# A change to a kernel

A Trainium2 kernel in raw Bass for eight cores. Each change is traced through the code before it is run; then its result is given, and at the end why.

## The inputs

From the reference program:

~~~python
kernel_name = 'mk_macaron_d1_jaxref_1024_1448ea'
def setup_inputs(seed: int = 0):
    np.random.seed(seed)
    _w = jnp.asarray
    def _L0_attn_setup():
        import jax, jax.numpy as jnp
        import numpy as np
        DIM = 1024
        DIM_HEAD = 128
        HEADS = 8
        DIM_INNER = DIM_HEAD * HEADS
        key = jax.random.key(seed)
        k_x, k_qkv, k_out = jax.random.split(key, 3)
        x = jax.random.normal(k_x, (2, 2048, DIM), dtype=jnp.float32)
        gamma = jnp.ones((DIM,), dtype=jnp.float32)
        w_qkv = jax.random.uniform(k_qkv, (DIM_INNER * 3, DIM), dtype=jnp.float32, minval=-1.0, maxval=1.0) / np.sqrt(DIM)
        w_out = jax.random.uniform(k_out, (DIM, DIM_INNER), dtype=jnp.float32, minval=-1.0, maxval=1.0) / np.sqrt(DIM_INNER)
        return {'x': x, 'gamma': gamma, 'w_qkv': w_qkv, 'w_out': w_out}
    _L0_attn_in = _L0_attn_setup()
    def _L0_ffn_setup():
        import jax, jax.numpy as jnp
        import numpy as np
        LORA_DIM = 16
        LORA_TOKEN_INDEX = 1
        B, S, D, H = (4, 2048, 1024, 4096)
        key = jax.random.key(seed)
        ks = jax.random.split(key, 6)
        x = jax.random.normal(ks[0], (B, S, D), dtype=jnp.float32)
        W1 = jax.random.normal(ks[1], (H, D), dtype=jnp.float32) * 0.02
        b1 = jnp.zeros((H,), dtype=jnp.float32)
        W2 = jax.random.normal(ks[2], (D, H), dtype=jnp.float32) * 0.02
        b2 = jnp.zeros((D,), dtype=jnp.float32)
        scale = jnp.asarray(0.001, dtype=jnp.float32)
        return {'x': x, 'W1': W1, 'b1': b1, 'W2': W2, 'b2': b2, 'scale': scale}
    _L0_ffn_in = _L0_ffn_setup()
    _d = {
        "L0_attn_x": _L0_attn_in["x"],
        "L0_attn_gamma": _L0_attn_in["gamma"],
        "L0_attn_w_qkv": _L0_attn_in["w_qkv"],
        "L0_attn_w_out": _L0_attn_in["w_out"],
        "L0_ffn_W1": _L0_ffn_in["W1"],
        "L0_ffn_b1": _L0_ffn_in["b1"],
        "L0_ffn_W2": _L0_ffn_in["W2"],
        "L0_ffn_b2": _L0_ffn_in["b2"],
        "L0_ffn_scale": _L0_ffn_in["scale"],
    }
    _x0 = _d["L0_attn_x"]
    _d["L0_attn_x"] = jax.random.normal(jax.random.fold_in(jax.random.key(seed), 1), (16, 2048, 1024), dtype=_x0.dtype)
    del _x0
    return _d
~~~

## The kernel

This version passes the check below. Parts that the changes do not touch are left out, as marked.

~~~python
import contextlib
import numpy as np
import ml_dtypes
import concourse.bass as bass
import concourse.mybir as mybir
F32 = mybir.dt.float32
BF16 = mybir.dt.bfloat16
AF = mybir.ActivationFunctionType
ALU = mybir.AluOpType
AX = mybir.AxisListType
bfnp = ml_dtypes.bfloat16
DM = 1024
S = 2048
BPC = 2
H = 4096
CC = 8
HC = 32
DH = 128
HEADS = 8
NHALF = 2
HPH = 4
SCALE_ATTN = DH ** -0.5
CUSH = 30.0
NT = 1024
LN_EPS = 1e-5
QO0, K0, V0 = 0, 5 * S, 8 * S
NSLAB = 24
SLABW = 4096
SM_B1, SM_GAM, SM_B2, SM_SCALE, SM_W = 0, HC, HC + CC, HC + 2 * CC, HC + 2 * CC + 1
def host_constants():
    c = {}
    c["ident_bf"] = np.eye(128, dtype=bfnp)
    j = np.arange(128)[None, :]
    k = np.arange(128)[:, None]
    c["tri_bf"] = np.where(j >= k, 1.0, 0.0).astype(bfnp)
    mask = np.zeros((128, 4), np.float32)
    for i in range(4):
        mask[32 * i, i] = 1.0
    c["mask_f32"] = mask
    return c
class Sig:
    def __init__(self, sem, step, known):
        self.sem, self.step, self.known = sem, step, known
        self.seen, self.n = {}, 0
    def up(self, key):
        self.n += self.step
        self.seen[key] = self.n
        return self.step
    def at(self, key):
        return self.known[key] if self.known is not None else 1
COMPUTE_SIGS = (
    "sum_mm", "sq_mm", "tr_mm", "even_mm", "h_mm", "w2_mm", "proj_mm", "nrm_mm", "s_mm", "rs_mm", "pv_mm", "op_mm",
# ... lines 53 to 56 left out
DMA_SIGS = ("ini", "late", "xp0", "xp1", "xp2", "xp3", "xr0", "xr1", "xr2", "xr3", "evw", "evq", "ev0", "ev1", "xs2", "fl0", "fl1", "wc0", "wc1", "wc2", "last") + tuple(
    f"xl{i}" for i in range(8)) + tuple(f"st{i}" for i in range(8))
def fresh(st, seq, ti):
    return ti == 0 and not (st == "f1" and seq > 0)
def quads(st, seq, ti):
    if fresh(st, seq, ti):
        return [(0, 0), (1, 0), (0, 1), (1, 1)] + [(q, nh) for q in range(2, 8) for nh in range(2)]
    return [(q, nh) for q in range(8) for nh in range(2)]
def chunk_steps(st, seq, ti, q, nh):
    if fresh(st, seq, ti) and q == 0 and (st == "f1" or nh == 1):
        return [(0, 1), (1, 2), (2, 3), (3, 4), (4, 5), (5, 6), (6, 8)]
    if fresh(st, seq, ti) and q == 1 and nh == 0:
        return [(0, 4), (4, 8)]
    return [(0, 8)]
def cold(st, seq, n0):
    return st == "f1" and seq == 0 and n0 < NT
def applied_by_pool(st, seq, n0, cc):
    return cold(st, seq, n0) and 4 <= cc < 7
def next_norms(st, seq, ti):
    if ti == 0:
        return (st, seq, NT), (st, seq, NT + 512)
    if st == "f1":
        return ("at", seq, 0), ("at", seq, 512)
    if seq + 1 < BPC:
        return ("f1", seq + 1, 0), ("f1", seq + 1, 512)
    return None
# ... lines 83 to 96 left out
USES = weight_uses()
USE_NO = {name: n for n, (name, _) in enumerate(USES)}
FEED = [n for n, (name, _) in enumerate(USES) if name[0] != "at"]
AHEAD = 3
UNITS = [(h, qb) for h in range(HEADS) for qb in range(4)]
def even_on_pe(n):
    kind, st, seq, ti, j = USES[n][0]
    return kind == "w1" and fresh(st, seq, ti) and j < 2
def even_bank(n):
    kind, st, seq, ti, j = USES[n][0]
    return ((5, 4) if st == "f1" else (4, 6))[j]
FIRST = [("v", 0, t) for t in range(8)]
FIRST += [(kind, h, nb) for kind in "qk" for h in range(2) for nb in range(2)]
FIRST += [("q", 0, 2), ("k", 0, 2), ("q", 1, 2), ("k", 1, 2)] + [("v", 0, t) for t in range(8, 12)]
FIRST += [("q", 0, 3), ("k", 0, 3)] + [("v", 0, t) for t in range(12, 16)]
LATER = [("q", 1, 3), ("k", 1, 3)]
LATER += [(kind, h, nb) for kind, h in (("q", 2), ("k", 2), ("q", 3), ("k", 3), ("q", 4), ("k", 4)) for nb in range(4)]
LATER += [("v", 1, t) for t in range(16)]
PART0 = [("p0", qb, oc) for qb in (2, 3) for oc in range(CC)]
for _h in range(5, HEADS):
    LATER += [(kind, _h, nb) for kind in "qk" for nb in range(4)]
    LATER += [PART0.pop(0) for _ in range((4, 4, 2)[_h - 5])]
LATER += PART0
HALVES = [(6, 6, 6, 6)] + [(6, 4, 5, 5)] * 5 + [(6, 5, 5, 2), (3, 3, 8, 8)]
TAIL = [(qb, oc) for oc in range(CC) for qb in (1, 2)] + [(3, oc) for oc in range(CC)]
def tail_on_pool(qb, oc):
    return qb == 2 or (qb == 3 and oc % 2 == 1)
def added(qb):
    return qb >= 2
class Order:
    def __init__(self):
        self.items, self.now, self.due, self.open, self.norm_at = [], 0.0, [], False, 0.0
    def settle(self):
        later, held = [], False
        for t, item in sorted(self.due, key=lambda d: d[0]):
            if t <= self.now and not (self.open and item[0] in ("norm", "bound")) and not (held and item[0] == "sq"):
                self.items.append(item)
            else:
                held = held or item[0] == "norm"
                later.append((t, item))
        self.due = later
    def hurry(self, ui):
        self.items += [item for t, item in sorted(self.due, key=lambda d: d[0])
                       if item[0] == "tail" and item[3] == ui]
        self.due = [d for d in self.due if not (d[1][0] == "tail" and d[1][3] == ui)]
    def add(self, item, time):
        self.items.append(item)
        self.now += time
        self.settle()
    def after(self, time, item):
        self.due.append((self.now + time, item))
    def half(self, kind, h, nb, half):
        self.open = half == 0
        if kind == "p0":
            self.open = False
            self.add(("p0", kind, h, nb, 1), 1.0)
            return
        self.add(("op" if kind == "op" else "proj", kind, h, nb, half), 1.0)
        if half == 1 and kind in "qk":
            t = max(1.5, self.norm_at + 0.1 - self.now)
            if h >= 2:
                self.after(t, ("sq", kind, h, nb))
            elif nb == 3:
                for i in range(4):
                    self.after(t, ("sq", kind, h, i))
            if nb == 3:
                self.after(t + 1.7, ("norm", kind, h))
                self.norm_at = self.now + t + 1.7
                if kind == "k":
                    for lag, what in ((4.5, "bound"), (6, "root"), (7.5, "shift")):
                        self.after(t + lag, (what, h))
def attn_order():
    o = Order()
    for group in FIRST:
        for half in range(2):
            o.half(*group, half)
    later = [group + (half,) for group in LATER for half in range(1 if group[0] == "p0" else 2)]
    later += [("op", 0, oc, half) for oc in range(CC) for half in range(2)]
    scored, g = [], 0
    for ui, (h, qb) in enumerate(UNITS):
        nkt = qb * 4 + 4
        todo = [(ui, kt) for kt in range(len([1 for u, _, _ in scored if u == ui]), nkt)]
        if ui + 1 < len(UNITS):
            todo += [(ui + 1, kt) for kt in range(AHEAD)]
        put = 0
        for kt in range(nkt):
            while todo and len(scored) <= AHEAD:
                u, k = todo.pop(0)
                o.add(("s",) + UNITS[u] + (k, g, u), 0.2)
                scored.append((u, k, g))
                g += 1
            u, k, gi = scored.pop(0)
            assert (u, k) == (ui, kt)
            o.add(("pv", h, qb, kt, gi, ui), 0.25)
            if kt == 1:
                o.hurry(ui - 1)
            if added(qb) and kt == 4 * qb + 1:
                o.items.append(("split", h, qb, ui))
            if kt % 4 == 3 and (kt >= 4 * qb or not added(qb)):
                o.add(("sum", h, qb, kt // 4, gi, ui), 0.25)
            while put < (HALVES[h][qb] * (kt + 1) + nkt - 1) // nkt:
                o.half(*later.pop(0))
                put += 1
        o.items.append(("tail", h, qb, ui))
        o.after(2.0, ("out", h, qb, ui))
    assert not later and not scored
    o.now += 100
    o.settle()
    return o.items
SCHED = attn_order()
S_BANK = (0, 1, 2)
SUM_OF = {i[4]: (i[5], i[3] // 4) for i in SCHED if i[0] == "pv"}
ADD_OF = {i[4]: i[4] + (i[3] == 0) for i in SCHED if i[0] == "pv" and added(i[2]) and i[3] < 4 * i[2]}
LAST_ADD = {i[5]: i[4] for i in SCHED if i[0] == "pv" and added(i[2]) and i[3] == 4 * i[2] - 1}
LAST_G = {i[5]: i[4] for i in SCHED if i[0] == "pv"}
LAST_OF = {}
for _item in SCHED:
    if _item[0] == "proj":
        LAST_OF[("qkv".index(_item[1]), _item[2] // (1 if _item[1] == "v" else 4))] = _item
LAST_PROJ = [i[1:4] for i in SCHED if i[0] == "proj"][-1]
def emit(tables):
    nc = bass.Bass("TRN2", target_bir_lowering=False)
    C = host_constants()
    xT = nc.dram_tensor("xT", [BPC, CC, 128, S], F32, kind="ExternalInput").ap()
    outT = nc.dram_tensor("outT", [BPC, CC, 128, S], F32, kind="ExternalOutput").ap()
    wall = nc.dram_tensor("wall", [NSLAB, 128, SLABW], F32, kind="ExternalInput").ap()
    smallh = nc.dram_tensor("smallh", [128, SM_W], F32, kind="ExternalInput").ap()
    evd = nc.dram_tensor("evd", [2, 2, 16, DM], BF16, kind="Internal").ap()
    consts = {k: nc.inline_tensor(v, name=k).ap() for k, v in C.items()}
    with contextlib.ExitStack() as ctx:
        def sb(name, shape, dtype):
            return ctx.enter_context(nc.sbuf_tensor(name, shape, dtype))
        R = sb("R", [128, CC * S], F32)
# ... lines 230 to 254 left out
        nrx = sb("nrx", [128, 4], F32)
        negm = sb("negm", [128, HEADS], F32)
        b1c = small[:, SM_B1:SM_B1 + HC]
        gamc = small[:, SM_GAM:SM_GAM + CC]
        scol = small[:, SM_SCALE:SM_SCALE + 1]
        F = [xn[:, 8192 + 4096 * i: 12288 + 4096 * i].bitcast(F32) for i in range(2)]
# ... lines 261 to 264 left out
        ps = [ctx.enter_context(nc.psum_tensor(f"ps{i}", [128, 512], F32)) for i in range(8)]
        p7b = ps[7][:, :].bitcast(BF16)
        g = {}
        for name in COMPUTE_SIGS:
            g[name] = Sig(ctx.enter_context(nc.semaphore(name=name)), 1, tables.get(name))
        for name in DMA_SIGS:
            g[name] = Sig(ctx.enter_context(nc.semaphore(name=name)), 16, tables.get(name))
        def rsl(cc, t0, w=512):
            return R[:, cc * S + t0: cc * S + t0 + w]
        def xsl(st, cc, n0, w=512):
            slot = (n0 // 512) if st == "at" else (n0 // 512) % 2
            c0 = slot * 4096 + cc * 512 + n0 % 512
            return xn[:, c0:c0 + w]
        def h_act(hc, nh):
            return arena[:, hc * NT + nh * 512: hc * NT + (nh + 1) * 512]
        def r_ready(e, st, seq, n0, cc):
            if st == "f1" and seq == 0:
                name = (f"xp{cc // 2}", f"xr{cc // 2}", "xs2", "xs2")[n0 // 512]
                e.wait_ge(g[name].sem, g[name].at((cc // 2, cc // 2, 7, 7)[n0 // 512]))
            elif st == "f1":
                for c in range(CC):
                    e.wait_ge(g[f"xl{c}"].sem, g[f"xl{c}"].at((seq, n0 // NT)))
            elif st == "at":
                e.wait_ge(g["res"].sem, g["res"].at((seq, "f1", cc, n0)))
            else:
# ... lines 290 to 296 left out
        def evicted(e, seq, kind, h, nb):
            name = evicter(kind, h)
            e.wait_ge(g[name].sem, g[name].at((seq, kind, h, nb)))
        def evicter(kind, h):
            return "proj_evd" if h >= (1 if kind == "v" else 2) else "proj_ev"
        def qcol(h, nb):
            return (QO0 + h * S if h < 5 else V0 + (h - 5) * S) + nb * 512
        def kcol(h, t0):
            return K0 + (h % 3) * S + t0
        def vcol(hh, kt):
            return V0 + hh * 4 * S + kt * 512
        def ln_places(st, n0):
            if n0 % NT == 0:
                return rstd if (st, n0) == ("f2", 0) else tB, tA, rstd, 6, 7
            return tC, tC, tC, 5, 4 if (st, n0) == ("at", 1536) else 7
        def four_squares(st, seq, n0):
            return n0 < NT and st != "at" and fresh(st, seq, 0)
        def sq_place(st, seq, n0, cc):
            if four_squares(st, seq, n0):
                return xn[:, 4096 + (cc % 4) * 512: 4608 + (cc % 4) * 512]
            return sqt[:, (cc % 2) * 512:(cc % 2 + 1) * 512]
        def pooled(st, seq, n0):
            return not (n0 < NT and st != "at" and fresh(st, seq, 0))
        def split_mean(st, seq, n0):
            return pooled(st, seq, n0) and not (st == "at" and n0 >= NT)
        def square_sum(st, n0):
            return evt[3] if (st, n0) == ("at", 1536) else evt[2]
        def pool_sum(st, seq, n0):
            return (st == "f2" and n0 < NT) or (cold(st, seq, n0) and n0 > 0)
        def even_place(n):
            return ps[even_bank(n)][:, :] if even_on_pe(n) else ev[n % 2]
        def lt_place(st, seq):
            return xn[0:16, 6144:7168] if fresh(st, seq, 0) else sqt[0:16, :]
        def odd_at(st, seq):
            return oddc[(2 * seq + (st == "f2")) % 2]
        def released(n):
# ... lines 333 to 340 left out
            if m == 3:
                return "op_mm", (seq, 3, CC - 1)
            half = [i[1:4] for i in SCHED if i[0] == "proj" and i[1] == "qkv"[m]
                    and i[2] // (1 if m == 2 else 4) == hh]
            return "proj_mm", (seq,) + half[-1]
        def attn_slab(e, name):
            n = USE_NO[name]
            e.wait_ge(g[f"wc{n % 3}"].sem, g[f"wc{n % 3}"].at(n))
            return wb[n % 3]
        def tensor_program(pe):
            freed = {}
            def bank_free(b):
                if b in freed:
                    name, key = freed[b]
                    pe.wait_ge(g[name].sem, g[name].at(key))
# ... lines 356 to 374 left out
            def ln_square(st, seq, n0, cc):
                k = (st, seq, n0)
                b = ln_places(st, n0)[4]
                if cc == 0:
                    bank_free(b)
                pe.wait_ge(g["sq"].sem, g["sq"].at((k, cc)))
                pe.matmul(ps[b][:, :], meanb[:, :], sq_place(st, seq, n0, cc), start=(cc == 0), stop=(cc == CC - 1)).then_inc(g["sq_mm"].sem, g["sq_mm"].up((k, cc)))
                freed[b] = ("var", k)
            def ln_four(st, seq, n0, half):
                k = (st, seq, n0)
                b = ln_places(st, n0)[4]
                if half == 0:
                    bank_free(b)
                pe.wait_ge(g["sqa"].sem, g["sqa"].at((k, 4 * half + 3)))
                pe.matmul(ps[b][:, :], meanb[:, :], sqt[:, 512:1024], start=(half == 0), stop=(half == 1)).then_inc(
                    g["sq_mm"].sem, g["sq_mm"].up((k, 4 * half + 3)))
                freed[b] = ("var", k)
            def turn_tokens(st, seq):
                pe.wait_ge(g["tok"].sem, g["tok"].at((st, seq)))
                bank_free(7)
                for cc in range(CC):
                    i = pe.transpose(p7b[0:16, cc * 128:(cc + 1) * 128], tk[:, cc * 16:(cc + 1) * 16], ident[:, :])
                i.then_inc(g["tr_mm"].sem, g["tr_mm"].up((st, seq)))
                freed[7] = ("lq_ev", (st, seq))
            def even_row(n):
                _, st, seq, ti, j = USES[n][0]
                pe.wait_ge(g["lt_ev"].sem, g["lt_ev"].at((st, seq)))
                bank_free(even_bank(n))
                pe.matmul(ps[even_bank(n)][:, :], ident[0:16, 0:1].broadcast_to([16, 128]),
                          lt_place(st, seq)[:, j * 512:(j + 1) * 512], start=True, stop=True).then_inc(g["even_mm"].sem, g["even_mm"].up(n))
                freed[even_bank(n)] = ("wbt", (n, 1))
# ... lines 406 to 426 left out
            def ffn(st, seq):
                f = (st, seq)
                for ti in range(2):
                    t0 = ti * NT
                    base = USE_NO[("w1", st, seq, ti, 0)]
                    for n, (q, nh) in enumerate(quads(st, seq, ti)):
# ... lines 433 to 438 left out
                        for c0, c1 in steps:
                            for i in range(4):
                                if c0 == 0:
                                    bank_free(i)
                                for cc in range(c0, c1):
                                    if i == 0 and cc % 4 == 0:
                                        pe.wait_ge(g["wbt"].sem, g["wbt"].at((use, cc // 4)))
                                    if i == 0 and len(steps) > 1:
                                        done = g["xnp" if applied_by_pool(st, seq, n0, cc) else "xnd"]
                                        pe.wait_ge(done.sem, done.at((st, seq, n0, cc)))
# ... lines 449 to 475 left out
            def start():
                for cc in range(CC):
                    ln_square("f1", 0, 0, cc)
                ln_mean("f1", 0, 0)
                pe.wait_ge(g["ini"].sem, g["ini"].at("all"))
                turn_tokens("f1", 0)
                even_row(0)
                even_row(1)
            def attn(seq):
                wo = {}
                def out_projection(qb, oc, b, f0, f1, first, last):
                    if oc == 0:
                        pe.wait_ge(g["oaev"].sem, g["oaev"].at((seq, (12 if f1 == HPH else 28) + qb)))
                    for f8 in range(f0, f1):
                        hh, fc = f8 // HPH, f8 % HPH
                        if hh not in wo:
                            wo[hh] = attn_slab(pe, ("at", seq, hh, 3))
                        o0 = qcol(f8, qb)
                        m = pe.matmul(ps[b][:, :], wo[hh][:, fc * 1024 + oc * 128: fc * 1024 + (oc + 1) * 128],
                                      arena[:, o0:o0 + 512], start=(first and f8 == f0), stop=(last and f8 == f1 - 1))
                    if last and f1 == HPH:
                        m.then_inc(g["op_mm"].sem, g["op_mm"].up((seq, "p0", qb, oc)))
                        freed[b] = ("resa", (seq, "p0", qb, oc))
                    elif last:
                        m.then_inc(g["op_mm"].sem, g["op_mm"].up((seq, qb, oc)))
                        freed[b] = ("ope" if tail_on_pool(qb, oc) else "resa", (seq, qb, oc))
                pe.wait_ge(g["late"].sem, g["late"].at("all"))
                turn, scoring, groups = 0, False, 0
                for item in SCHED:
                    what = item[0]
                    if what in ("proj", "op", "p0", "norm", "bound"):
                        rot = (6, 7) if scoring else (0, 1, 2)
                        b = rot[turn % len(rot)]
                    if what == "proj":
                        _, kind, h, nb, half = item
# ... lines 511 to 527 left out
                        if half == 1:
                            m.then_inc(g["proj_mm"].sem, g["proj_mm"].up((seq, kind, h, nb)))
                            freed[b] = (evicter(kind, h), (seq, kind, h, nb))
                            turn += 1
                    elif what == "op":
                        _, _, qb, oc, half = item
                        if half == 0:
                            bank_free(b)
                        out_projection(qb, oc, b, 4 * half, 4 * half + 4, half == 0, half == 1)
                        turn += half
                    elif what == "p0":
                        _, _, qb, oc, _ = item
                        bank_free(b)
                        out_projection(qb, oc, b, 0, HPH, True, True)
                        turn += 1
                    elif what == "norm":
                        _, kind, h = item
                        bank_free(b)
# ... lines 546 to 550 left out
                        turn += 1
                    elif what == "bound":
                        h = item[1]
                        bank_free(b)
# ... lines 555 to 558 left out
                        turn += 1
                    elif what == "s":
                        _, h, qb, kt, gi, ui = item
                        if not scoring:
                            scoring, turn = True, 0
                        w0 = 128 * max(0, kt - 4 * qb)
                        b = S_BANK[gi % 3]
                        bank_free(b)
                        if qb == 0 and kt == 0:
                            for kind in "qk":
                                evicted(pe, seq, kind, h, 3)
                            evicted(pe, seq, "v", h // 4, 15)
                        q0 = qcol(h, qb)
                        k0 = kcol(h, kt * 128)
                        pe.matmul(ps[b][:, w0:512], arena[:, k0:k0 + 128], arena[:, q0 + w0:q0 + 512],
                                  start=True, stop=True).then_inc(g["s_mm"].sem, g["s_mm"].up((seq, gi)))
                        freed[b] = ("exp", (seq, gi))
                    elif what == "pv":
                        _, h, qb, kt, gi, ui = item
                        w0 = 128 * max(0, kt - 4 * qb)
                        ob, p0 = 3 + ui % 2, (gi % 8) * 512
                        name = "mask" if kt >= 4 * qb else "exp"
                        pe.wait_ge(g[name].sem, g[name].at((seq, gi)))
                        if kt == 0:
                            bank_free(ob)
                        v0 = vcol(h // 4, kt) + (h % 4) * 128
                        pe.matmul(ps[ob][:, w0:512], arena[:, v0:v0 + 128], pb[:, p0 + w0:p0 + 512],
                                  start=(kt == 0), stop=(kt == 4 * qb + 3)).then_inc(
                            g["pv_mm"].sem, g["pv_mm"].up((seq, gi)))
                        freed[ob] = ("oaev", (seq, ui))
                    elif what == "sum":
                        _, h, qb, batch, gi, ui = item
                        if ui == len(UNITS) - 1:
                            for cc in range(4):
                                ln_square("f2", seq, 0, cc)
                        if batch == 0 or added(qb):
                            bank_free(5)
                        if added(qb):
                            pe.wait_ge(g["hi"].sem, g["hi"].at((seq, ui)))
                            pe.wait_ge(g["lo"].sem, g["lo"].at((seq, ui)))
                            pe.matmul(ps[5][:, :], onesb[:, :], hi, start=True, stop=False)
                            pe.matmul(ps[5][:, :], onesb[:, :], lo, start=False, stop=False)
                        for j in range(4):
                            kt = 4 * batch + j
                            w0 = 128 * max(0, kt - 4 * qb)
                            p0 = ((gi - 3 + j) % 8) * 512
                            m = pe.matmul(ps[5][:, w0:512], onesb[:, :], pb[:, p0 + w0:p0 + 512],
                                          start=(kt == 0), stop=(kt == 4 * qb + 3))
                        m.then_inc(g["rs_mm"].sem, g["rs_mm"].up((seq, ui, batch)))
                        freed[5] = ("take", (seq, ui))
                ln_mean("f2", seq, 0)
                for n, (qb, oc) in enumerate(TAIL):
                    bank_free(n % 4)
                    out_projection(qb, oc, n % 4, 0 if qb == 1 else HPH, HEADS, True, True)
                    for cc in {1: (4, 5), 2: (6, 7)}.get(n, ()):
                        ln_square("f2", seq, 0, cc)
# ... lines 615 to 630 left out
        def scalar_program(act):
            held = {}
            def free(name):
                for s, k in held.get(name, ()):
                    act.wait_ge(g[s].sem, g[s].at(k))
            def ln_square(st, seq, n0, cc):
                k = (st, seq, n0)
                r_ready(act, st, seq, n0, cc)
                slot = f"xq{cc % 4}" if four_squares(st, seq, n0) else f"sqt{cc % 2}"
                free(slot)
                act.activation(sq_place(st, seq, n0, cc), rsl(cc, n0), AF.Square).then_inc(g["sq"].sem, g["sq"].up((k, cc)))
                if not pooled(st, seq, n0) or cc % 4 == 3:
                    held[slot] = [("sq_mm", (k, cc))]
                else:
                    held[slot] = [("sqa", (k, max(cc, cc // 4 * 4 + 1)))]
            def ln_musq(st, seq, n0):
                k = (st, seq, n0)
                _, mus, _, b, _ = ln_places(st, n0)
                if mus is tA:
                    free("tA")
                act.wait_ge(g["sum_mm"].sem, g["sum_mm"].at(k))
                act.activation(mus[:, :], ps[b][:, :], AF.Square).then_inc(g["musq"].sem, g["musq"].up(k))
            def ln_rstd(st, seq, n0):
                k = (st, seq, n0)
                _, mus, dev, _, _ = ln_places(st, n0)
                if dev is rstd:
                    free("rstd")
                act.wait_ge(g["var"].sem, g["var"].at(k))
                act.activation(dev[:, :], mus[:, :], AF.Ln, bias=cols[:, 1:2] if st == "at" else cols[:, 0:1]).then_inc(
                    g["lnv"].sem, g["lnv"].up(k))
                act.wait_ge(g["lnv"].sem, g["lnv"].at(k))
                act.activation(dev[:, :], dev[:, :], AF.Exp, scale=-0.5).then_inc(g["rstd"].sem, g["rstd"].up(k))
                held["tA"] = [("xnd", (st, seq, n0, CC - 1))]
                held["rstd"] = [("xnd", (st, seq, n0, CC - 1))]
            def ln_squares(st, seq, n0, cc0=0, cc1=CC):
                for cc in range(cc0, cc1):
                    ln_square(st, seq, n0, cc)
            def tokens(st, seq):
# ... lines 669 to 680 left out
                act.dma_start(evd[par][0], lt).then_inc(g["evw"].sem, g["evw"].up((st, seq)))
                if not fresh(st, seq, 0):
                    act.wait_ge(g["evw"].sem, g["evw"].at((st, seq)))
                act.copy(sqt[0:16, :].rearrange("t (b s o) -> t b s o", b=2, s=4),
# ... lines 685 to 713 left out
            def mean_copy(st, seq, n0):
                act.copy(evt[n0 // 512][:, :], ps[ln_places(st, n0)[3]][:, :]).then_inc(
                    g["mcopy"].sem, g["mcopy"].up((st, seq, n0)))
# ... lines 717 to 762 left out
            def attn(seq):
                act.wait_ge(g["res"].sem, g["res"].at((seq, "f1", CC - 1, S - 512)))
                turn, scoring, groups = 0, False, 0
                for item in SCHED:
                    what = item[0]
                    if what == "s" and not scoring:
                        scoring, turn = True, 0
                    if what in ("norm", "bound", "p0") or (what == "op" and item[4] == 1):
                        turn += 1
                    if what == "proj" and item[4] == 1:
                        _, kind, h, nb, half = item
                        rot = (6, 7) if scoring else (0, 1, 2)
                        b = rot[turn % len(rot)]
                        turn += 1
                        if evicter(kind, h) == "proj_evd":
                            continue
                        act.wait_ge(g["proj_mm"].sem, g["proj_mm"].at((seq, kind, h, nb)))
                        if kind == "q":
                            i = act.mul(arena[:, qcol(h, nb):qcol(h, nb) + 512], ps[b][:, :], float(SCALE_ATTN))
                        elif kind == "k":
                            i = act.copy(arena[:, kcol(h, nb * 512):kcol(h, nb * 512) + 512], ps[b][:, :])
                        else:
                            i = act.copy(arena[:, vcol(h, nb):vcol(h, nb) + 512], ps[b][:, :])
                        i.then_inc(g["proj_ev"].sem, g["proj_ev"].up((seq, kind, h, nb)))
                        if groups == 2:
                            ln_musq("at", seq, 1536)
                        if groups == 5:
                            ln_rstd("at", seq, 1536)
                        groups += 1
                    elif what == "split" and item[3] == len(UNITS) - 1:
                        ln_squares("f2", seq, 0, 0, 4)
                    elif what == "tail":
                        _, h, qb, ui = item
                        rec = tA if ui % 2 == 0 else tB
                        if ui >= 2:
                            act.wait_ge(g["oaev"].sem, g["oaev"].at((seq, ui - 2)))
                        act.wait_ge(g["rs_mm"].sem, g["rs_mm"].at((seq, ui, qb)))
                        act.activation(rec[:, :], ps[5][:, :], AF.Ln).then_inc(g["take"].sem, g["take"].up((seq, ui)))
                        act.wait_ge(g["take"].sem, g["take"].at((seq, ui)))
                        act.activation(rec[:, :], rec[:, :], AF.Exp, scale=-1.0).then_inc(
                            g["recip"].sem, g["recip"].up((seq, ui)))
                    elif what == "root":
                        h = item[1]
                        act.wait_ge(g["nprod"].sem, g["nprod"].at((seq, h, 1)))
                        act.activation(nrx[:, 3:4], nrx[:, 2:3], AF.Ln, scale=float(DM * DM), bias=cols[:, 1:2]).then_inc(
                            g["nln"].sem, g["nln"].up((seq, h)))
                        act.wait_ge(g["nln"].sem, g["nln"].at((seq, h)))
                        act.activation(nrx[:, 3:4], nrx[:, 3:4], AF.Exp, scale=0.5).then_inc(
                            g["nsqrt"].sem, g["nsqrt"].up((seq, h)))
                    elif what == "s":
                        _, h, qb, kt, gi, ui = item
                        w0 = 128 * max(0, kt - 4 * qb)
# ... lines 815 to 817 left out
                        if gi >= 8:
                            if gi - 8 in ADD_OF:
                                act.wait_ge(g["rowacc"].sem, g["rowacc"].at((seq, ADD_OF[gi - 8])))
                                act.wait_ge(g["pv_mm"].sem, g["pv_mm"].at((seq, gi - 8)))
                            else:
# ... lines 823 to 833 left out
                for n, (qb, oc) in enumerate(TAIL):
                    if not tail_on_pool(qb, oc):
                        continue
                    i = copied.index((qb, oc))
# ... lines 838 to 853 left out
        def vector_program(dve):
            held = {}
            def free(name):
                for s, k in held.get(name, ()):
                    dve.wait_ge(g[s].sem, g[s].at(k))
            def ln_add(st, seq, n0, j):
                k = (st, seq, n0)
                t = ln_places(st, n0)[0]
                if j == 0 and st != "at":
                    r_ready(dve, st, seq, n0, 0)
                if j == 0 or st == "at" or cold(st, seq, n0):
                    r_ready(dve, st, seq, n0, j + 1)
                if j == 0:
# ... lines 867 to 876 left out
            def ln_sum(st, seq, n0):
                for j in range(7):
                    ln_add(st, seq, n0, j)
            def ln_var(st, seq, n0):
                k = (st, seq, n0)
                dve.wait_ge(g["musq"].sem, g["musq"].at(k))
                dve.wait_ge(g["sq_mm"].sem, g["sq_mm"].at((k, CC - 1)))
                _, mus, _, _, b = ln_places(st, n0)
                dve.tensor_sub(mus[:, :], ps[b][:, :], mus[:, :]).then_inc(g["var"].sem, g["var"].up(k))
            def ln_one(st, seq, n0, cc):
# ... lines 887 to 892 left out
                t = tB if cc % 2 == 0 else tA
                mine = [c for c in range(cc) if c % 2 == cc % 2 and not applied_by_pool(st, seq, n0, c)]
                if mine:
                    dve.wait_ge(g["xnd"].sem, g["xnd"].at((st, seq, n0, mine[-1])))
# ... lines 897 to 920 left out
            def ln_apply(st, seq, n0, c0=0):
                for cc in range(c0, CC):
                    if not applied_by_pool(st, seq, n0, cc):
                        ln_one(st, seq, n0, cc)
            def make(n, half):
# ... lines 926 to 944 left out
            def make_slab(n):
                make(n, 0)
                make(n, 1)
# ... lines 948 to 1003 left out
            def start():
                ln_sum("f1", 0, 0)
                ln_var("f1", 0, 0)
                first_tokens("f1", 0)
                ln_one("f1", 0, 0, 0)
                ln_one("f1", 0, 0, 1)
                make(0, 0)
                ln_one("f1", 0, 0, 2)
                ln_one("f1", 0, 0, 3)
                make(0, 1)
                ln_var("f1", 0, 512)
                ln_one("f1", 0, 0, 7)
            def attn(seq):
                def residual(key, qb, oc, b):
                    dve.wait_ge(g["op_mm"].sem, g["op_mm"].at(key))
                    if key == (seq, 3, oc):
                        dve.wait_ge(g["resa"].sem, g["resa"].at((seq, "p0", 3, oc)))
                    dve.tensor_add(rsl(oc, qb * 512), rsl(oc, qb * 512), ps[b][:, :]).then_inc(
                        g["resa"].sem, g["resa"].up(key))
# ... lines 1023 to 1030 left out
                for item in SCHED:
# ... lines 1032 to 1037 left out
                    if what == "proj" and item[4] == 1:
# ... lines 1039 to 1041 left out
                        if evicter(kind, h) == "proj_evd":
                            dve.wait_ge(g["proj_mm"].sem, g["proj_mm"].at((seq, kind, h, nb)))
                            if kind == "q" and h >= 5 and nb == 0:
                                dve.wait_ge(g["pv_mm"].sem, g["pv_mm"].at((seq, LAST_G[15])))
                            if kind == "k" and h >= 3 and nb == 0:
                                dve.wait_ge(g["pv_mm"].sem, g["pv_mm"].at((seq, LAST_G[4 * (h - 3) + 3])))
                            if kind == "q":
                                i = dve.tensor_scalar_mul(arena[:, qcol(h, nb):qcol(h, nb) + 512], ps[b][:, :],
# ... lines 1050 to 1091 left out
                    elif what == "shift":
                        h = item[1]
                        dve.wait_ge(g["nsqrt"].sem, g["nsqrt"].at((seq, h)))
                        if seq > 0:
                            dve.wait_ge(g["exp"].sem, g["exp"].at((seq - 1, LAST_G[31])))
                        dve.tensor_scalar(negm[:, h:h + 1], nrx[:, 3:4], -1.01, float(CUSH), ALU.mult,
                                          ALU.add).then_inc(g["nneg"].sem, g["nneg"].up((seq, h)))
                    elif what == "split":
                        _, h, qb, ui = item
                        dve.wait_ge(g["rowacc"].sem, g["rowacc"].at((seq, LAST_ADD[ui])))
                        if held.get("hi"):
                            dve.wait_ge(g["rs_mm"].sem, g["rs_mm"].at(held["hi"]))
# ... lines 1104 to 1107 left out
                    elif what == "out":
# ... lines 1109 to 1111 left out
                        dve.wait_ge(g["recip"].sem, g["recip"].at((seq, ui)))
                        dve.wait_ge(g["pv_mm"].sem, g["pv_mm"].at((seq, LAST_G[ui])))
                        dve.tensor_mul(arena[:, o0:o0 + 512], ps[3 + ui % 2][:, :], rec[:, :]).then_inc(
                            g["oaev"].sem, g["oaev"].up((seq, ui)))
# ... lines 1116 to 1137 left out
        def gpsimd_program(pool):
            held = {}
            def attn_load(n):
                sig, key = released(n - 3)
                pool.wait_ge(g[sig].sem, g[sig].at(key))
                ld = g[f"wc{n % 3}"]
                pool.dma_start(wb[n % 3][:, :], wall[USES[n][1]], max_dma_last_dim=4096).then_inc(ld.sem, ld.up(n))
            def ln_add(st, seq, n0, j):
# ... lines 1146 to 1150 left out
                if j == 0:
                    if st == "f2":
                        pool.wait_ge(g["nrm_mm"].sem, g["nrm_mm"].at((seq, "k", HEADS - 1)))
                    i = pool.tensor_add(t[:, :], rsl(0, n0), rsl(1, n0))
                else:
# ... lines 1156 to 1176 left out
            def start():
                cst = g["cst"]
                pool.memset(nrx[:, 0:4], 1.0).then_inc(cst.sem, cst.up("warm"))
                pool.memset(meanb[:, :], 1.0 / DM)
                pool.memset(meanf[:, :], 1.0 / DM)
                pool.memset(onesb[:, :], 1.0)
                pool.memset(cols[:, 0:1], LN_EPS)
                pool.memset(cols[:, 1:2], 1e-30).then_inc(cst.sem, cst.up("all"))
                for j in range(7):
                    ln_add("f1", 0, 512, j)
                ln_apply("f1", 0, 0)
                ln_apply("f1", 0, 512)
            def add_squares(k, c0, c1):
                s = square_sum(k[0], k[2])
                for cc in range(c0, c1):
# ... lines 1192 to 1196 left out
                    if cc % 4 == 1:
                        i = pool.tensor_add(s[:, :], sqt[:, 0:512], sqt[:, 512:1024])
                    elif cc % 4 == 2:
                        i = pool.tensor_add(s[:, :], s[:, :], sqt[:, 0:512])
                    else:
# ... lines 1202 to 1204 left out
            def split_sum(k):
                t = ln_places(k[0], k[2])[0]
                pool.wait_ge(g["add"].sem, g["add"].at((k, 6)))
                if held.get("split"):
                    pool.wait_ge(g["sum_mm"].sem, g["sum_mm"].at(held["split"]))
                pool.tensor_copy(shi, t[:, :]).then_inc(g["shi"].sem, g["shi"].up(k))
                pool.wait_ge(g["shi"].sem, g["shi"].at(k))
                pool.tensor_sub(slo, t[:, :], shi).then_inc(g["slo"].sem, g["slo"].up(k))
                held["split"] = k
            def f1(seq):
                first = USE_NO[("at", seq, 0, 2)]
# ... lines 1216 to 1234 left out
            def attn(seq):
                first = USE_NO[("at", seq, 0, 2)]
                slab_of = {("at", seq, hh, m): n for n, (name, _) in enumerate(USES) for hh in range(2) for m in range(4)
                           if name == ("at", seq, hh, m)}
                pool.wait_ge(g["late"].sem, g["late"].at("all"))
                for item in SCHED:
                    what = item[0]
                    if what == "proj":
                        _, kind, h, nb, half = item
                        m, hh = "qkv".index(kind), h // (1 if kind == "v" else 4)
                        n = slab_of[("at", seq, hh, m)] + 3
                        if LAST_OF[(m, hh)] == item and n < first + 8:
                            attn_load(n)
                    elif what == "s" and item[3] >= 4 * item[2]:
                        _, h, qb, kt, gi, ui = item
                        c0 = (gi % 8) * 512 + 128 * (kt - 4 * qb)
                        pool.wait_ge(g["exp"].sem, g["exp"].at((seq, gi)))
                        pool.tensor_mul(pb[:, c0:c0 + 128], pb[:, c0:c0 + 128], tri[:, :]).then_inc(
                            g["mask"].sem, g["mask"].up((seq, gi)))
                    elif what == "s" and added(item[2]) and item[3] > 0:
                        _, h, qb, kt, gi, ui = item
                        p1, p0 = (gi % 8) * 512, ((gi - 1) % 8) * 512
                        pool.wait_ge(g["exp"].sem, g["exp"].at((seq, gi)))
                        if kt == 1:
                            if held.get("rowsum"):
                                pool.wait_ge(g["lo"].sem, g["lo"].at(held["rowsum"]))
                            held["rowsum"] = (seq, ui)
                            i = pool.tensor_add(rowsum, pb[:, p0:p0 + 512], pb[:, p1:p1 + 512])
                        else:
                            pool.wait_ge(g["rowacc"].sem, g["rowacc"].at((seq, gi - 1)))
                            i = pool.tensor_add(rowsum, rowsum, pb[:, p1:p1 + 512])
                        i.then_inc(g["rowacc"].sem, g["rowacc"].up((seq, gi)))
                    elif what == "op" and item[4] == 0 and item[3] >= 2:
                        ln_add("f2", seq, 0, item[3] - 2)
                ln_add("f2", seq, 0, 6)
                for i, (qb, oc) in enumerate([t for t in TAIL if tail_on_pool(*t)]):
                    pool.wait_ge(g["ope"].sem, g["ope"].at((seq, qb, oc)))
                    pool.wait_ge(g["resa"].sem, g["resa"].at((seq, "p0", qb, oc)))
# ... lines 1273 to 1277 left out
            for seq in range(BPC):
                f1(seq)
                attn(seq)
                for ti in range(2):
# ... lines 1282 to 1285 left out
                    for oc in range(CC):
# ... lines 1287 to 1297 left out
                        for back in range(CC):
                            if seq + 1 < BPC and (back == oc - 1 or back == oc == CC - 1):
                                st, ld = g[f"st{back}"], g[f"xl{back}"]
                                pool.wait_ge(st.sem, st.at((seq, ti)))
# ... lines 1302 to 1306 left out
        def sync_program(sp):
            R3 = R[:, :].rearrange("p (cc s) -> p cc s", cc=CC)
            def x_block(blk):
                for c in range(4):
                    s = g[f"xr{c}" if blk else f"xp{c}"]
                    sp.dma_start(R3[:, 2 * c:2 * c + 2, blk * 512:(blk + 1) * 512],
                                 xT[0][2 * c:2 * c + 2, :, blk * 512:(blk + 1) * 512].rearrange(
                                     "c p s -> p c s")).then_inc(s.sem, s.up(c))
            def even_load(k, n):
# ... lines 1316 to 1320 left out
                sp.wait_ge(sig.sem, sig.at((st, seq)))
                before = [m for m in FEED[:k] if m % 2 == n % 2 and not even_on_pe(m)]
                if before:
                    sp.wait_ge(g["wbt"].sem, g["wbt"].at((before[-1], 1)))
# ... lines 1325 to 1329 left out
            for k, n in enumerate(FEED):
# ... lines 1331 to 1335 left out
                if 2 <= k < 2 + CC:
                    s = g["xs2"]
                    sp.dma_start(rsl(k - 2, NT, NT), xT[0][k - 2][:, NT:S]).then_inc(s.sem, s.up(k - 2))
                if not even_on_pe(n):
                    even_load(k, n)
                for half in range(2):
# ... lines 1342 to 1364 left out
def build():
    _, counts = emit({})
    nc, _ = emit(counts)
    return nc
def weight_slabs(w_qkv, w_out, w1, w2):
    f32 = np.float32
    out = np.empty((NSLAB, 128, SLABW), f32)
    out[0:8] = np.asarray(w1, f32).reshape(8, 512, CC, 128).transpose(0, 3, 2, 1).reshape(8, 128, SLABW)
    out[8:16] = np.asarray(w2, f32).reshape(CC, 128, 4, 8, 128).transpose(0, 4, 3, 2, 1).reshape(8, 128, SLABW)
    qkv = np.asarray(w_qkv, f32).reshape(3, 2, 512, CC, 128).transpose(1, 0, 4, 3, 2).reshape(2, 3, 128, SLABW)
    wo = np.asarray(w_out, f32).reshape(DM, 2, 4, 128).transpose(1, 3, 2, 0).reshape(2, 128, SLABW)
    for hh in range(NHALF):
        out[16 + hh * 4:19 + hh * 4] = qkv[hh]
        out[19 + hh * 4] = wo[hh]
    return out
# ... lines 1380 to 1398 left out
def gather_outputs(results):
    outs = []
    for r in results:
        o = np.asarray(r["outT"]).reshape(BPC, DM, S).transpose(0, 2, 1)
        outs.append(o)
    return np.ascontiguousarray(np.concatenate(outs, axis=0))
from concourse.bass_utils import run_bass_kernel_spmd
def kernel(**inputs):
    maps = shard_inputs(**inputs)
    nc = build()
    res = run_bass_kernel_spmd(nc, maps, core_ids=list(range(8)))
    return gather_outputs(res.results)
~~~

## The check

Each version is built for the chip and then run in the instruction-level simulator with its race detector on. The run must end, and the outputs must be finite and agree with the reference within bounds. A version can fail by a data race, a semaphore race, a deadlock, NaN or inf, wrong values, a read of memory that it has not written, or a refusal by the build. The simulator fills memory that was never written with NaN and refuses most reads of bytes that still belong to an earlier tile.

## Change 1, to the kernel above

~~~diff
--- before.py
+++ after.py
@@ -113,16 +113,13 @@
 LATER += [(kind, h, nb) for kind, h in (("q", 2), ("k", 2), ("q", 3), ("k", 3), ("q", 4), ("k", 4)) for nb in range(4)]
 LATER += [("v", 1, t) for t in range(16)]
 PART0 = [("p0", qb, oc) for qb in (2, 3) for oc in range(CC)]
-for _h in range(5, HEADS):
-    LATER += [(kind, _h, nb) for kind in "qk" for nb in range(4)]
-    LATER += [PART0.pop(0) for _ in range((4, 4, 2)[_h - 5])]
-LATER += PART0
-HALVES = [(6, 6, 6, 6)] + [(6, 4, 5, 5)] * 5 + [(6, 5, 5, 2), (3, 3, 8, 8)]
+LATER += [(kind, h, nb) for h in range(5, HEADS) for kind in "qk" for nb in range(4)] + PART0
+HALVES = [(4, 5, 8, 8)] + [(3, 3, 6, 8)] * 5 + [(3, 3, 5, 7), (2, 3, 8, 8)]
 TAIL = [(qb, oc) for oc in range(CC) for qb in (1, 2)] + [(3, oc) for oc in range(CC)]
 def tail_on_pool(qb, oc):
     return qb == 2 or (qb == 3 and oc % 2 == 1)
-def added(qb):
-    return qb >= 2
+def added(h, qb):
+    return qb == 2 or (qb == 3 and h < HEADS - 1)
 class Order:
     def __init__(self):
         self.items, self.now, self.due, self.open, self.norm_at = [], 0.0, [], False, 0.0
@@ -190,9 +187,9 @@
             o.add(("pv", h, qb, kt, gi, ui), 0.25)
             if kt == 1:
                 o.hurry(ui - 1)
-            if added(qb) and kt == 4 * qb + 1:
+            if added(h, qb) and kt == 4 * qb + 1:
                 o.items.append(("split", h, qb, ui))
-            if kt % 4 == 3 and (kt >= 4 * qb or not added(qb)):
+            if kt % 4 == 3 and (kt >= 4 * qb or not added(h, qb)):
                 o.add(("sum", h, qb, kt // 4, gi, ui), 0.25)
             while put < (HALVES[h][qb] * (kt + 1) + nkt - 1) // nkt:
                 o.half(*later.pop(0))
@@ -206,8 +203,8 @@
 SCHED = attn_order()
 S_BANK = (0, 1, 2)
 SUM_OF = {i[4]: (i[5], i[3] // 4) for i in SCHED if i[0] == "pv"}
-ADD_OF = {i[4]: i[4] + (i[3] == 0) for i in SCHED if i[0] == "pv" and added(i[2]) and i[3] < 4 * i[2]}
-LAST_ADD = {i[5]: i[4] for i in SCHED if i[0] == "pv" and added(i[2]) and i[3] == 4 * i[2] - 1}
+ADD_OF = {i[4]: i[4] + (i[3] == 0) for i in SCHED if i[0] == "pv" and added(i[1], i[2]) and i[3] < 4 * i[2]}
+LAST_ADD = {i[5]: i[4] for i in SCHED if i[0] == "pv" and added(i[1], i[2]) and i[3] == 4 * i[2] - 1}
 LAST_G = {i[5]: i[4] for i in SCHED if i[0] == "pv"}
 LAST_OF = {}
 for _item in SCHED:
@@ -588,12 +585,12 @@
                         freed[ob] = ("oaev", (seq, ui))
                     elif what == "sum":
                         _, h, qb, batch, gi, ui = item
-                        if ui == len(UNITS) - 1:
+                        if ui == len(UNITS) - 1 and batch == qb:
                             for cc in range(4):
                                 ln_square("f2", seq, 0, cc)
-                        if batch == 0 or added(qb):
+                        if batch == 0 or added(h, qb):
                             bank_free(5)
-                        if added(qb):
+                        if added(h, qb):
                             pe.wait_ge(g["hi"].sem, g["hi"].at((seq, ui)))
                             pe.wait_ge(g["lo"].sem, g["lo"].at((seq, ui)))
                             pe.matmul(ps[5][:, :], onesb[:, :], hi, start=True, stop=False)
@@ -789,7 +786,7 @@
                         if groups == 5:
                             ln_rstd("at", seq, 1536)
                         groups += 1
-                    elif what == "split" and item[3] == len(UNITS) - 1:
+                    elif what == "sum" and item[3:] == (3, LAST_G[31], 31):
                         ln_squares("f2", seq, 0, 0, 4)
                     elif what == "tail":
                         _, h, qb, ui = item
@@ -1251,7 +1248,7 @@
                         pool.wait_ge(g["exp"].sem, g["exp"].at((seq, gi)))
                         pool.tensor_mul(pb[:, c0:c0 + 128], pb[:, c0:c0 + 128], tri[:, :]).then_inc(
                             g["mask"].sem, g["mask"].up((seq, gi)))
-                    elif what == "s" and added(item[2]) and item[3] > 0:
+                    elif what == "s" and added(item[1], item[2]) and item[3] > 0:
                         _, h, qb, kt, gi, ui = item
                         p1, p0 = (gi % 8) * 512, ((gi - 1) % 8) * 512
                         pool.wait_ge(g["exp"].sem, g["exp"].at((seq, gi)))
~~~

### Trace

1. Hunks in diff order.
 - LATER: the 16 p0 groups move behind all q/k projections of heads 5 to 7, and HALVES is renumbered. This touches banks 6/7 in order, and the k ring, V region and weight-slab timing.
 - `added(h, qb)`: unit 31 (h 7, qb 3) leaves the Pool row-sum path. Its split goes, and sums are issued at kt 3, 7, 11, 15.
 - ADD_OF and LAST_ADD follow the new predicate.
 - PE sum: the f2 squares are gated by `batch == qb`; bank 5 and the hi/lo waits use the new predicate.
 - ACT: `ln_squares("f2", seq, 0, 0, 4)` is triggered by the last sum of unit 31 instead of by its split.
 - Pool: the rowsum branch uses the new predicate.

2. Does HALVES still use up `later`? Groups: 2 + 24 + 16 + 24 = 66, so 132 halves, plus 16 p0 and 16 op halves = 164. New HALVES: 25 + 5·20 + 18 + 21 = 164. `assert not later` holds.

3. Projection deadlines. Items finish at q2/k2 20, q3/k3 36, q4/k4 52, v1 84, head 5 100, head 6 116, head 7 132. Supply at head ends: 25, 45, 65, 85, 105, 125, 143, 164. The first score of the next head is issued at kt 13 of a qb 3 unit, since each trip pushes kt+3. In such a unit with 8 halves, kt 0..12 have put ceil(8·13/16) = 7.

4. Is v1 complete before s(4,0,0)? PE there executes `evicted(pe, seq, "v", h // 4, 15)`. Before unit (3,3): 65+3+3+6 = 77; plus 7 is 84. Item 84 is exactly v(1,15) half 1, placed at kt 12, just ahead of the score. The margin is zero, but the order is right. DVE evicts it, and no printed DVE item before it needs the later score.

5. Head 5: before kt 13 of unit (4,3) the count is 85+12+7 = 104, against 100 needed. Head 6: 105+12 = 117 before unit (5,3), against 116. Head 7: 125+3+3+5 = 136 before unit (6,3), against 132. Heads 2, 3 and 4 (q/k) are done at least a unit early. Head 1's last groups are items 1 to 4, one per kt in unit 0.

6. Norm chain for head 5, the tightest. Item 100 falls at kt 4 of unit (4,3). Due times after it: norm 3.2, bound 6.0, root 7.5, shift 9.0. Elapsed: item 101 leaves the group open at 1.9; 102 closes it at 3.8, where norm enters. Item 103 reaches 5.7 open; 104 at kt 12 closes at 7.6, where bound and then root enter. The unit ends near 10, so shift enters inside it. If the exp of s(5,0,0) needs negm, does PE block? The first PE score needing that exp's bank is s(5,0,3), at kt 0 of the next unit, after shift. Bound is already on PE. No cycle.

7. Can root go ahead of bound while a group is open, with ACT then stalled on `nprod`? The thinnest case for a head's bound is 5 halves in 12 trips, a gap of at most three trips. PE's pv instructions in such a gap use exps issued three trips earlier, so PE still reaches bound. Shift is 3.0 behind bound and stays behind.

8. Region reuse. k(5) takes k(2)'s ring slot, waiting for LAST_G[11]; k(4) item 46 lands in head 2 and waits for LAST_G[7]; k(3) completes its first group in unit 5 and waits for LAST_G[3]. q(5,0) half 1 is item 86, in head 4, and waits for LAST_G[15]. Each awaited pv is earlier in PE order than the second half of the projection group. These waits name keys, so they are data-safe too.

9. Do the moved p0 groups break a wait? Items 133 to 148 sit in head 6 and in units 28/29. `out_projection` waits at oc 0 for oaev 12+qb, head 3, long finished. Op items begin at 149 in unit 30; their second half waits for oaev 28, whose out item enters 2.0 after unit 28, inside unit 29. LAST_OF and LAST_PROJ are recomputed, and LAST_PROJ is still (k,7,3). Slab order is in weight_uses, left out; the relative order of last projections per slab is unchanged, and p0 only comes later. `turn` advances once per p0 on PE and ACT alike; DVE's counter is partly left out.

10. Unit 31 sums. Batch 0: `bank_free(5)` waits for take of unit 30, whose tail item precedes. The matmul at kt 0 has start, kt 15 has stop; batches 1 to 3 accumulate in bank 5 with no other opener there. The tail waits for `rs_mm` at (seq, 31, 3), signalled by batch 3. Column windows w0 = 0, 128, 256, 384 apply only to kt 12..15, after full-width writes.

11. Ring of 8 in pb. For unit 31, exps leave ADD_OF, so reuse falls to the branch whose body is left out; SUM_OF gives (31, kt//4), and all four keys are now signalled. s(gi) comes at pv gi-3, while the sum covering gi-8 comes by gi-5. No cycle. In the sum loop, slots `gi-3+j` are the four just consumed. Pool's diagonal masks precede pv through `mask`, and the sum follows those pvs on PE, so masked data is read.

12. Removed split of unit 31: it took waits on rowacc and held hi with it. PE no longer waits hi/lo there, DVE gets no item, and Pool makes no rowacc for it. The next sequence's holders then name unit 30, whose keys exist. Rowsum waiters stay paired.

13. f2 squares. Item[3:] is (batch, gi, ui) = (3, LAST_G[31], 31), matching the tuple, so ACT fires once. PE's `batch == qb` fires at the same item, before the sum matmuls. Does PE wait on ACT while ACT waits on PE? ACT's squares need residuals of op(0, 0..3); those ops come earlier, with item 164 at kt 14. No cycle on the printed lines. These squares open bank 7, which rot (6,7) also uses: an op after on bank 7 would wait in `bank_free` for `var`, which needs squares that PE issues only in the TAIL loop. At kt 14 put reaches ceil(7.5) = 8, so none follows kt 15. Without the batch test, PE would wait at kt 3 for squares that ACT makes only at the last sum of unit 31; the test closes that.

14. Calls of `added`: every printed caller passes two arguments. Row sums over bf16 pb in fp32 PSUM stay accurate.

15. Weighing. No fault was found. The riskiest place is the zero-margin v1 deadline of step 4, closed by item 84 at kt 12 ahead of s(4,0,0); next is bank 7, closed by `batch == qb` and the empty kt 15. What is left is unseen lines, chiefly the DVE norm scratch and slab release. The forecast is a pass.

Verdict before the run: it passes the check (chance of passing: 85 in 100).

### Result

The version passed the check. It also gave the right result on a Trainium2 chip.

## Why change 1 passed

A near version deadlocked:

~~~text
DeadlockException: Deadlock detected!
simulate(): machine quiescent with 5 timeline(s) still parked — deadlock:
  Core 0: DVE waits for PE, PE waits for DVE.
  Core 0: DVE is stuck at I-22649 (EventSemaphore, just before kernel.py:1050): proj_mm (Sem106) is 71 and must be >= 72. PE I-4232 (Matmult, kernel.py:519) would add 1, but comes 11 instructions after I-4221, where PE is stuck; 120 more instructions would add to it.
  Core 0: PE is stuck at I-4221 (EventSemaphore, just before kernel.py:570): proj_evd (Sem121) is 39 and must be >= 40. DVE I-22650 (TensorCopy, kernel.py:1050) would add 1, but comes 1 instruction after I-22649, where DVE is stuck; 88 more instructions would add to it.
[cut]
~~~

From that version to this one:

~~~diff
--- before.py
+++ after.py
@@ -115,5 +115,5 @@
 PART0 = [("p0", qb, oc) for qb in (2, 3) for oc in range(CC)]
 LATER += [(kind, h, nb) for h in range(5, HEADS) for kind in "qk" for nb in range(4)] + PART0
-HALVES = [(4, 5, 7, 8)] + [(3, 3, 6, 8)] * 5 + [(3, 3, 5, 7), (3, 3, 8, 8)]
+HALVES = [(4, 5, 8, 8)] + [(3, 3, 6, 8)] * 5 + [(3, 3, 5, 7), (2, 3, 8, 8)]
 TAIL = [(qb, oc) for oc in range(CC) for qb in (1, 2)] + [(3, oc) for oc in range(CC)]
 def tail_on_pool(qb, oc):
~~~

The tightest place is the first score of head 4. On PE, the `"s"` branch with `qb == 0 and kt == 0` runs `evicted(pe, seq, "v", h // 4, 15)`, so v(1,15) must be projected earlier in PE's own order. `LATER` makes its second half item 84. `HALVES` gives 25+20+20 = 65 before head 3 and 77 before unit (3,3). There kt 12 has put ceil(8·13/16) = 7, which is item 84, and s(4,0,0) is issued at kt 13.

The near version has `(4, 5, 7, 8)`, one half fewer in head 0. Its count is 83 at kt 12, stays 83 at kt 13, and item 84 comes at kt 14, behind the score. PE then waits for DVE's eviction, and DVE waits for a matmul that PE has queued later.

The message agrees. The groups up to v(1,15) are 30 in `FIRST` plus 2+24+16, which gives `proj_mm` 72; those evicted by DVE are 24+16 = 40, the `proj_evd` value. I-4232 comes 11 instructions after I-4221. The extra half in head 0 is repaid in head 7 (`(2, 3, 8, 8)`), so both sum to 164. The rule is from the code: a wait may not precede, in one engine's order, the work that its signal depends on.

The trace in hindsight. Step 4 decided it: it found item 84 at kt 12, ahead of s(4,0,0), with zero margin, and the near version missed that slot by one half. The recount gives the same 164, the same deadlines 20 to 132, 104 against 100, and 117 against 116. The pass settles, for this version, what rested on left-out lines: the pb reuse branch in step 11, slab order and DVE's counter in step 9, and the norm scratch on DVE named in step 15. The run on the chip gave the right result as well.

To carry over. When a change reorders or re-paces work interleaved by a static schedule, count for each wait on an engine the exact slot of the last item it needs on that same engine. Matching totals do not show that the prefix sums meet each deadline.
